# A change to a kernel

A Trainium2 kernel in raw Bass. Each change is traced through the code before it is run; then its result is given, and at the end why.

## The inputs

From the reference program:

~~~python
kernel_name = 'mk_macaron_d4_jaxref_r8_a52e1c'
~~~

The reference program's inputs, by name, type and shape:

~~~text
L0_attn_x: float32 [8, 256, 128]
L0_attn_w_qkv: float32 [128, 384]
L0_attn_w_out: float32 [128, 128]
L0_ffn_wqkv: float32 [2, 128, 1536]
L0_ffn_q_scale: float32 [2, 64]
L0_ffn_k_scale: float32 [2, 64]
L0_ffn_wo: float32 [2, 512, 128]
L0_ffn_ln_g: float32 [2, 128]
L0_ffn_ln_b: float32 [2, 128]
L0_ffn_w1: float32 [2, 128, 682]
L0_ffn_b1: float32 [2, 682]
L0_ffn_w2: float32 [2, 341, 128]
L0_ffn_b2: float32 [2, 128]
L1_attn_w_qkv: float32 [128, 384]
L1_attn_b_qkv: float32 [384]
L1_attn_w_out: float32 [128, 128]
L1_attn_b_out: float32 [128]
L1_ffn_W_fc: float32 [512, 128]
L1_ffn_W_proj: float32 [128, 512]
L2_attn_random_phases: float32 [128]
L2_attn_W_mag: float32 [128, 128]
L2_attn_b_mag: float32 [128]
L2_attn_W_q: float32 [128, 128]
L2_attn_b_q: float32 [128]
L2_attn_ln_g: float32 [512]
L2_attn_ln_b: float32 [512]
L2_attn_W1: float32 [256, 512]
L2_attn_b1: float32 [256]
L2_attn_W2: float32 [128, 256]
L2_attn_b2: float32 [128]
L2_ffn_W: float32 [128, 128]
L2_ffn_b: float32 [128]
L2_ffn_V_r: float32 [128, 32]
L2_ffn_C: float32 [128, 32]
L3_attn_gamma: float32 [128]
L3_attn_w_qkva: float32 [384, 128]
L3_ffn_ln1_g: float32 [128]
L3_ffn_ln1_b: float32 [128]
L3_ffn_ln2_g: float32 [128]
L3_ffn_ln2_b: float32 [128]
L3_ffn_mha_wq: float32 [2, 128, 16, 8]
L3_ffn_mha_bq: float32 [2, 16, 8]
L3_ffn_mha_wk: float32 [2, 128, 16, 8]
L3_ffn_mha_bk: float32 [2, 16, 8]
L3_ffn_mha_wv: float32 [2, 128, 16, 8]
L3_ffn_mha_bv: float32 [2, 16, 8]
L3_ffn_mha_wo: float32 [2, 16, 8, 128]
L3_ffn_mha_bo: float32 [2, 128]
L3_ffn_mha_rw: float32 [128, 2]
L3_ffn_mha_rb: float32 [2]
L3_ffn_ffn_rw: float32 [128, 8]
L3_ffn_ffn_rb: float32 [8]
L3_ffn_fw1: float32 [8, 128, 256]
L3_ffn_fw2: float32 [8, 256, 128]
~~~

## The kernel

This version passes the check below. Parts that the changes do not touch are left out, as marked.

~~~python
from contextlib import ExitStack
import numpy as np
import concourse.bass as bass
from concourse import mybir
F32 = mybir.dt.float32
BF16 = mybir.dt.bfloat16
U32 = mybir.dt.uint32
ALU = mybir.AluOpType
ACT = mybir.ActivationFunctionType
AXX = mybir.AxisListType.X
P = 128
BATCH, SEQ = 8, 256
TOKENS = BATCH * SEQ
CHUNK = 512
NCHUNK = TOKENS // CHUNK
PER = CHUNK // SEQ
# ... lines 17 to 20 left out
INNER = L0_HEADS * L0_DIM
# ... lines 22 to 24 left out
HEADS, KD = 16, P // 16
# ... lines 26 to 28 left out
    at, out = 0, {}
# ... lines 30 to 47 left out
PARTS, STACKS = 3, 4
# ... lines 49 to 64 left out
        self.sem, self.base = sem, base
# ... lines 66 to 69 left out
        self.eng, self.sem, self.n = eng, sem, 0
    def did(self, inst):
        inst.then_inc(self.sem, 1)
        self.n += 1
    def wait_ge(self):
        self.eng.wait_ge(self.sem, self.n)
class Arena:
    def __init__(self, whole, columns):
        self.whole, self.columns, self.used = whole, columns, 0
    def take(self, columns, rows=P):
        at = self.used
# ... lines 81 to 83 left out
    def take_bf16(self, columns, rows=P):
# ... lines 85 to 91 left out
class Kern:
    def __init__(self, nc, ctx, ins, out):
# ... lines 94 to 106 left out
        self.whole = self.sbuf("arena", [P, self.arena_n])
        self.ps = ctx.enter_context(nc.psum_tensor("ps", [P, BANKS, BANK], F32))
        self.scratch = nc.dram_tensor("scratch", (STACKS, 2 * (PARTS + 2), P, SEQ), BF16, kind="Internal").ap()
# ... lines 110 to 119 left out
    def sbuf(self, name, shape, dtype=F32):
# ... lines 121 to 132 left out
    def K(self, name):
        at, n = CONST[name]
        return self.const[:, at:at + n]
    def C(self, name):
        return self.cols[:, COL[name]:COL[name] + 1]
    def wp(self, group, name):
        at, n = W[group][name]
        return self.wt[group][:, at:at + n]
    def mm(self, o, lhsT, rhs, start=True, stop=True):
        return self.nc.tensor.matmul(o, lhsT, rhs, start=start, stop=stop, skip_group_check=True)
# ... lines 143 to 145 left out
        self.arena = k.arena()
    def sig(self, name, per):
        return self.k.flag(name, per)
    def wait_ge(self, eng, flag, n):
        if n > 0:
            eng.wait_ge(flag.sem, flag.at(n))
# ... lines 152 to 161 left out
class Norm(Stage):
    def __init__(self, k, src, dst, eps, sq, sd, scale=None, shift=None):
        super().__init__(k, "norm")
        self.src, self.dst, self.eps, self.sq, self.sd, self.scale, self.shift = src, dst, eps, sq, sd, scale, shift
        self.centered, self.squared, self.summed = self.sig("centered", NCHUNK), self.sig("squared", NCHUNK), self.sig("summed", NCHUNK)
        self.logged, self.inverted = self.sig("logged", NCHUNK), self.sig("inverted", NCHUNK)
        self.done = self.sig("done", NCHUNK)
    def sig(self, name, per):
        return self.k.flag(f"norm_{name}", per)
    def wait_done(self, eng, c):
        self.wait_ge(eng, self.done, c + 1)
    def tensor(self, eng, src_ready=None):
        k, ps = self.k, self.k.ps
        for c in range(NCHUNK + 1):
            if c < NCHUNK:
                if src_ready is not None:
                    src_ready(eng, c)
                k.mm(ps[:, 2 * c, :], k.K("center"), self.src[:, chunk(c)]).then_inc(self.centered.sem, 1)
            if c > 0:
                self.wait_ge(eng, self.squared, c)
                k.mm(ps[:, 2 * c - 1, :], k.K("mean"), self.sq[:, chunk(c - 1)]).then_inc(self.summed.sem, 1)
    def scalar(self, eng):
        k, ps, S = self.k, self.k.ps, self.k.nc.scalar
        S.preload_act_table_set("natural_log_exp_and_others")
        for c in range(NCHUNK + 1):
            if c < NCHUNK:
                self.wait_ge(eng, self.centered, c + 1)
                S.activation(self.sq[:, chunk(c)], ps[:, 2 * c, :], ACT.Square).then_inc(self.squared.sem, 1)
            if c > 0:
                sd = self.sd[:, chunk(c - 1)]
                self.wait_ge(eng, self.summed, c)
                S.activation(sd, ps[:, 2 * c - 1, :], ACT.Ln, bias=k.C(self.eps)).then_inc(self.logged.sem, 1)
                self.wait_ge(eng, self.logged, c)
                S.activation(sd, sd, ACT.Exp, scale=-0.5).then_inc(self.inverted.sem, 1)
    def vector(self, eng, ch):
        k, ps, V = self.k, self.k.ps, self.k.nc.vector
        for c in range(NCHUNK):
            self.wait_ge(eng, self.inverted, c + 1)
            d = self.dst[:, chunk(c)]
            if self.scale is None:
                h = V.tensor_tensor(d, ps[:, 2 * c, :], self.sd[:, chunk(c)], ALU.mult)
            else:
                ch.did(V.scalar_tensor_tensor(d, ps[:, 2 * c, :], k.C(self.scale), self.sd[:, chunk(c)], ALU.mult, ALU.mult))
                ch.wait_ge()
                h = V.tensor_scalar(d, d, k.C(self.shift), None, ALU.add)
# ... lines 207 to 223 left out
class L0Attend(Stage):
    GROUPS, BLOCKS, TILES = 2 * BATCH, 8, 4
    def __init__(self, k, l):
        super().__init__(k, "l0_attend")
        a = self.arena
        self.l, self.w = l, f"L0f{l}"
        self.H = [a.take(CHUNK) for _ in range(2)]
        self.tabs = [a.take(2 * SEQ).rearrange("p (t s) -> p t s", t=2) for _ in range(4)]
# ... lines 232 to 238 stand in the diff
        self.oT = [a.take(4 * SEQ).rearrange("p (j s) -> p j s", j=4) for _ in range(2)]
        self.rn = [a.take(64).rearrange("p (x m) -> p x m", x=4) for _ in range(2)]
        self.mx, self.negm, self.total, self.rinv = ([a.take(8) for _ in range(2)] for _ in range(4))
        C, N, G = NCHUNK, self.BLOCKS * NCHUNK, self.GROUPS
        self.low_shifted, self.high_shifted = self.sig("low_shifted", C), self.sig("high_shifted", C)
# ... lines 244 to 249 stand in the diff
        self.exped, self.inverted, self.scaled, self.turned, self.turn_copied = (
# ... lines 251 to 281 stand in the diff
        self.wait_ge(eng, self.normed, 4 * c)
        for half in range(2):
            for m in range(4):
                o = k.mm(k.ps[32 * m:32 * m + 32, 7, :], k.K("headsum"), self.sq[2 * m + half], start=half == 0, stop=half == 1)
        o.then_inc(self.norm_summed.sem, 1)
    def score(self, eng, G):
        k, ps, mm = self.k, self.k.ps, self.k.mm
        b, g, at = G // 2, G % 2, G // 2 % PER * SEQ
        y = self.y[b // PER % 2]
        self.wait_ge(eng, self.placed, self.BLOCKS * (b // PER) + 4)
# ... lines 292 to 295 left out
        for half in range(2):
            for j in range(4):
                rows = slice(32 * j, 32 * j + 32)
                mm(ps[:, j, 0:P], y[rows, 2 * g + half, at:at + P], y[rows, 4 + 2 * g + half, at:at + P], start=False, stop=half == 1)
        for half in range(2):
            for w in range(2):
                q0 = at + P + w * WINDOW
                for j in range(4):
                    rows = slice(32 * j, 32 * j + 32)
                    o = mm(ps[w * WINDOW:(w + 1) * WINDOW, j, P:SEQ], y[rows, 2 * g + half, q0:q0 + WINDOW], self.keys(y[rows, 4 + 2 * g + half, at:at + SEQ], w),
# ... lines 306 to 310 left out
    def turn(self, eng, q):
        k, G, p = self.k, q // 2, q % 2
        self.wait_ge(eng, self.scaled, q + 1)
        if p:
            self.wait_ge(eng, self.turn_copied, q)
        else:
            self.wait_ge(eng, self.o_copied, G)
        self.wait_ge(eng, self.added, (G - 1) // 2)
        for j in range(2):
            for t in range(2):
                o = k.nc.tensor.transpose(k.ps[:, 6, (2 * j + t) * P:(2 * j + t + 1) * P], self.prob[G % 2][:, 2 * p + j, t, :], k.K("ident"))
        o.then_inc(self.turned.sem, 1)
    def weigh(self, eng, G):
        k, mm = self.k, self.k.mm
        b, g = G // 2, G % 2
        self.wait_ge(eng, self.turn_copied, 2 * G + 2)
        self.wait_ge(eng, self.mixed, 32 * (b + 1))
        va = self.va[b % 3]
        for p in range(2):
            pt = self.probT[(2 * G + p) % 4]
            for x, (t, s0, n) in enumerate(((0, 0, P), (1, 0, WINDOW), (1, WINDOW, WINDOW))):
                for j in range(2):
                    h, at = 4 * g + 2 * p + j, p * SEQ + t * P + s0
                    o = mm(k.ps[L0_DIM * j:L0_DIM * (j + 1), 6, at:at + n], va[:, x, h * L0_DIM:(h + 1) * L0_DIM], pt[:, j, t, s0:s0 + n])
        o.then_inc(self.weighed.sem, 1)
    def sum_heads(self, eng, b):
        k = self.k
        self.wait_ge(eng, self.o_copied, min(2 * b + 3, self.GROUPS))
        for j in range(4):
            o = k.mm(k.ps[:, 6, 0:SEQ], k.wp(self.w, "wo")[:, j * P:(j + 1) * P], self.oT[b % 2][:, j, :], start=j == 0, stop=j == 3)
        o.then_inc(self.summed.sem, 1)
    def tensor(self, eng, ch):
# ... lines 343 to 393 stand in the diff
        rn = self.rn[b // PER % 2]
        if p == 0:
            self.wait_ge(eng, self.topped, G + 1)
        self.wait_ge(eng, self.turned, 2 * (G - 2) + p + 1)
        for j in (2 * p, 2 * p + 1):
            for t in range(2):
                at = 2 * j + t
# ... lines 401 to 457 stand in the diff
        self.k.nc.vector.tensor_copy(self.probT[q % 4].rearrange("p j t s -> p (j t s)"), self.k.ps[:, 6, :]).then_inc(self.turn_copied.sem, 1)
    def invert(self, eng, ch, q):
        G, at = q // 2, q % 2 * 4
        self.wait_ge(eng, self.exped, q + 1)
        self.k.nc.vector.reciprocal(self.rinv[G % 2][:, at:at + 4], self.total[G % 2][:, at:at + 4]).then_inc(self.inverted.sem, 1)
    def shift_high(self, eng, c):
        self.wait_ge(eng, self.valued, self.TILES * (c - 1))
        dv, sv = seqs(self.H[c % 2][64:P, :]), seqs(self.k.X0[64:P, chunk(c)])
        V = self.k.nc.vector
        V.memset(dv[:, :, 0:1], 0.0)
# ... lines 468 to 473 stand in the diff
            for half in range(2):
                tab, col = self.tabs[2 * x + half], k.C(f"L0_{name}s{l}_{half}")
                V.tensor_scalar(tab[:, 0, :], cos, col, None, ALU.mult)
# ... lines 477 to 484 stand in the diff
                self.wait_ge(eng, self.scored, G + 1)
                ch.did(V.tensor_reduce(self.mx[G % 2], ps[:, 0:4, 0:SEQ].rearrange("p j (t s) -> p j t s", t=2), AXX, ALU.max))
                ch.wait_ge()
                V.scalar_tensor_tensor(self.negm[G % 2].rearrange("p (j t) -> p j t", t=2), self.mx[G % 2].rearrange("p (j t) -> p j t", t=2), -1.0, rq,
                                       ALU.mult, ALU.mult).then_inc(self.topped.sem, 1)
            b = self.batch_at(G)
            if b is not None:
# ... lines 492 to 526 stand in the diff
            self.wait_ge(eng, self.spread, PER * c + b + 1)
# ... lines 528 to 538 stand in the diff
        y = self.y[c % 2]
        self.wait_ge(eng, self.rotated, 2 * z + 2)
        self.wait_ge(eng, self.scored, 4 * (c - 1))
        G.tensor_tensor(y[:, i, :], first[:, 0, :], second[:, 1, :], ALU.add).then_inc(self.placed.sem, 1)
        G.tensor_tensor(y[:, i + 1, :], second[:, 0, :], first[:, 1, :], ALU.add).then_inc(self.placed.sem, 1)
    def scale(self, eng, q):
        G, p = q // 2, q % 2
        pr = self.prob[G % 2][:, 2 * p:2 * p + 2].rearrange("p j t s -> p (j t) s")
        rinv = self.rinv[G % 2][:, 4 * p:4 * p + 4].unsqueeze(2).to_broadcast([P, 4, P])
        self.wait_ge(eng, self.inverted, q + 1)
        self.k.nc.gpsimd.tensor_tensor(pr, pr, rinv, ALU.mult).then_inc(self.scaled.sem, 1)
# ... lines 550 to 556 stand in the diff
        for b in range(BATCH):
            va = self.va[b % 3]
            self.wait_ge(eng, self.v_copied, 2 * b + 2)
            self.wait_ge(eng, self.mixed, 32 * b)
            eng.dma_start(va[0:64, 1, :], va[0:64, 2, :]).then_inc(self.mixed.sem, 16)
# ... lines 562 to 580 stand in the diff
        a = self.arena
        self.l, self.w, self.last = l, f"L0f{l}", last
        self.H2, self.N2 = a.take(TOKENS), a.take(TOKENS)
        self.norm = Norm(k, self.H2, self.N2, "eps5", a.take(TOKENS), a.take(TOKENS), f"L0_lg{l}", f"L0_lb{l}")
# ... lines 585 to 589 left out
    def tensor(self, eng, ch):
        k, ps, mm = self.k, self.k.ps, self.k.mm
        w1, w2 = k.wp(self.w, "w1"), k.wp(self.w, "w2")
# ... lines 593 to 613 left out
    def scalar(self, eng, ch):
        k, ps, S = self.k, self.k.ps, self.k.nc.scalar
# ... lines 616 to 618 left out
        for c in range(NCHUNK):
            for j, (at, n) in enumerate(HID_BLOCKS):
# ... lines 621 to 623 left out
                S.activation(self.g[j % 2][0:n, :], ps[0:n, 2 * (j % 2) + 1, :], ACT.Gelu,
                             bias=k.C(f"L0_b1{self.l}_{3 + j}")[0:n, :]).then_inc(self.gelued.sem, 1)
    def vector(self, eng, ch):
        k, ps, V = self.k, self.k.ps, self.k.nc.vector
# ... lines 628 to 630 left out
        for c in range(NCHUNK):
            cs = chunk(c)
            self.wait_ge(eng, self.down, c - 1)
            for j, (at, n) in enumerate(HID_BLOCKS):
                self.wait_ge(eng, self.gelued, 3 * c + j + 1)
                V.scalar_tensor_tensor(self.hh[c % 2][0:n, j * CHUNK:(j + 1) * CHUNK], ps[0:n, 2 * (j % 2), :],
                                       k.C(f"L0_b1{self.l}_{j}")[0:n, :], self.g[j % 2][0:n, :], ALU.add, ALU.mult).then_inc(self.gated.sem, 1)
            self.wait_ge(eng, self.down, c + 1)
            x = V.scalar_tensor_tensor(k.X0[:, cs], ps[:, 4 + c % 2, :], k.C(f"L0_b2{self.l}"), k.X0[:, cs], ALU.add, ALU.add)
# ... lines 640 to 643 left out
class L0Scan(Stage):
    def __init__(self, k):
# ... lines 646 to 652 left out
        self.projected, self.copied = self.sig("projected", 3 * NCHUNK), self.sig("copied", 2 * NCHUNK)
        self.keyed, self.added = self.sig("keyed", 2 * NCHUNK), self.sig("added", NCHUNK)
        self.weighed, self.out, self.done = self.sig("weighed", 2 * NCHUNK), self.sig("out", NCHUNK), self.sig("done", NCHUNK)
    def tensor(self, eng, ch):
        k, ps, mm = self.k, self.k.ps, self.k.mm
# ... lines 658 to 661 left out
        for i, (wn, dn) in enumerate((("kT", "dft_k1"), ("kT", "dft_k2"), ("vT", "dft_v1"), ("vT", "dft_v2"), ("qT", "dft_v1"), ("qT", "dft_v2"))):
            mm(ps[:, i // 4, (i % 4) * P:(i % 4 + 1) * P], k.wp("L0a", wn), k.K(dn))
        mm(ps[:, 1, 2 * P:3 * P], k.K("idft1"), k.wp("L0a", "out"))
        mm(ps[:, 1, 3 * P:4 * P], k.K("idft2"), k.wp("L0a", "out")).then_inc(self.folded.sem, 1)
        self.wait_ge(eng, self.fold_copied, 1)
        for c in range(NCHUNK):
            self.norm.wait_done(eng, max(c, 2))
            for i in range(6):
# ... lines 670 to 676 left out
                if i % 2 == 1:
                    m.then_inc(self.projected.sem, 1)
# ... lines 679 to 684 left out
    def scalar(self, eng, ch):
        k, ps, S = self.k, self.k.ps, self.k.nc.scalar
# ... lines 687 to 690 left out
        for c in range(NCHUNK):
            self.wait_ge(eng, self.projected, 3 * c + 1)
            S.activation(self.k1[:, chunk(c)], ps[:, 0, :], ACT.Copy).then_inc(self.copied.sem, 1)
            S.activation(self.t2[:, chunk(c)], ps[:, 1, :], ACT.Copy).then_inc(self.copied.sem, 1)
    def vector(self, eng, ch):
        k, ps, V = self.k, self.k.ps, self.k.nc.vector
# ... lines 697 to 700 left out
        for c in range(NCHUNK):
# ... lines 702 to 704 left out
            self.wait_ge(eng, self.projected, 3 * c + 2)
# ... lines 706 to 711 left out
            self.wait_ge(eng, self.projected, 3 * c + 3)
# ... lines 713 to 717 left out
        G = self.k.nc.gpsimd
# ... lines 719 to 721 left out
class Spike(Stage):
# ... lines 723 to 729 left out
        self.up, self.relued, self.squared = (self.sig(n, 4 * NCHUNK) for n in ("up", "relued", "squared"))
        self.down, self.copied = self.sig("down", NCHUNK), self.sig("copied", NCHUNK)
    def tensor(self, eng, ch):
        k, ps, mm = self.k, self.k.ps, self.k.mm
# ... lines 734 to 736 left out
        for c in range(NCHUNK):
            self.norm.wait_done(eng, max(c, 1))
            for j in range(4):
                self.wait_ge(eng, self.relued, 4 * c + j - 3)
                mm(ps[:, j, :], k.wp("L1f", "fcT")[:, j * P:(j + 1) * P], self.h[:, chunk(c)]).then_inc(self.up.sem, 1)
# ... lines 742 to 744 left out
            for j in range(4):
                self.wait_ge(eng, self.squared, 4 * c + j + 1)
                m = mm(ps[:, ob, :], k.wp("L1f", "projT")[:, j * P:(j + 1) * P], self.relu[c % 2][:, j * CHUNK:(j + 1) * CHUNK], start=j == 0, stop=j == 3)
            m.then_inc(self.down.sem, 1)
    def scalar(self, eng, ch):
        k, ps, S = self.k, self.k.ps, self.k.nc.scalar
        self.norm.scalar(eng)
        for c in range(NCHUNK):
            self.wait_ge(eng, self.down, c - 1)
            for j in range(4):
# ... lines 755 to 758 left out
                S.activation(r, r, ACT.Square).then_inc(self.squared.sem, 1)
# ... lines 760 to 762 left out
        k, V = self.k, self.k.nc.vector
# ... lines 764 to 779 left out
class SmallHeads(Stage):
    PAIRS, QUADS, LAG = HEADS // 2, HEADS // 4, 25
    STACKS, ROWS = STACKS, KD * len(SLOTS)
    def __init__(self, k, name, group, tag, members, causal):
# ... lines 784 to 787 left out
        self.whole = [a.take(TOKENS) for _ in range(self.STACKS)]
# ... lines 789 to 795 left out
        self.va = [a.take(2 * HEADS * 3 * (KD + 1)).rearrange("p (n d) -> p n d", n=2 * HEADS) for _ in range(3)]
# ... lines 797 to 805 left out
        self.scale = float(1.0 / np.sqrt(np.float32(KD)))
        self.n1 = P if causal else SEQ
        U, H = self.units, HEADS
        self.cleared, self.opened = self.sig("cleared", 1), self.sig("opened", 1)
        self.projected, self.biased, self.low = (self.sig(n, U) for n in ("projected", "biased", "low"))
        self.valued, self.v_copied = self.sig("valued", U), self.sig("v_copied", U)
# ... lines 812 to 823 left out
    def steps(self):
        for s in range(-2 * HEADS, HEADS * (self.units + 2) + 12):
            yield s, s // HEADS, s % HEADS
    def pair_at(self, s):
        g = (s - self.LAG) // 2
        return g if s % 2 and 0 <= g < self.PAIRS * self.units else None
# ... lines 830 to 839 left out
    def heads_tensor(self, eng):
        k_, ps, mm, T, U = self.k, self.k.ps, self.k.mm, self.k.nc.tensor, self.units
        for s, k, i in self.steps():
# ... lines 843 to 845 left out
            if i == 0 and self.is_unit(u):
                self.wait_ge(eng, self.biased, u)
                self.wait_ge(eng, self.v_copied, k)
# ... lines 849 to 855 left out
                o.then_inc(self.projected.sem, 1)
# ... lines 857 to 866 left out
            if i == 5 and self.is_unit(u):
                self.wait_ge(eng, self.raw_copied, u + 1)
                self.wait_ge(eng, self.mx_copied, min(k, U))
                self.wait_ge(eng, self.v_copied, min(k, U))
# ... lines 871 to 875 left out
            if i == 7 and self.is_unit(k):
# ... lines 877 to 882 left out
                o.then_inc(self.valued.sem, 1)
            if i == 9 and self.is_unit(u):
                self.wait_ge(eng, self.scaled, u + 1)
                self.wait_ge(eng, self.v_copied, min(k + 1, U))
# ... lines 887 to 892 left out
            if self.is_unit(k):
                e, q, kk = i % 2, self.q[k % self.STACKS], self.kk[k % self.STACKS]
                rows = slice(64 * e, 64 * e + self.ROWS)
# ... lines 896 to 904 left out
            if g is not None:
                u, x = g // self.PAIRS, g % self.PAIRS
                q, kk, bank = self.q[u % self.STACKS], self.kk[u % self.STACKS], 2 + 2 * (g % 2)
# ... lines 908 to 911 left out
                for t, (st, cnt, at) in enumerate(((0, SEQ, 0), (SEQ - self.n1, self.n1, SEQ))):
                    for e in range(2):
                        rows = slice(64 * e, 64 * e + self.ROWS + PARTS)
# ... lines 915 to 917 left out
            if w is not None:
# ... lines 919 to 922 left out
                if x == 0:
                    self.wait_ge(eng, self.v_copied, u + 1)
# ... lines 925 to 933 left out
    def heads_scalar(self, eng):
        k_, ps, S = self.k, self.k.ps, self.k.nc.scalar
        for s, k, i in self.steps():
# ... lines 937 to 939 left out
            if i == 0 and self.is_unit(u):
                self.wait_ge(eng, self.projected, u + 1)
# ... lines 942 to 952 left out
            if i == 7 and self.is_unit(k):
                self.wait_ge(eng, self.valued, k + 1)
# ... lines 955 to 958 left out
                self.values_scalar(k).then_inc(self.v_copied.sem, 1)
# ... lines 960 to 964 left out
            if g is not None:
                bank, both = 2 + 2 * (g % 2), SEQ + self.n1
                self.wait_ge(eng, self.shifted, g + 1)
                self.wait_ge(eng, self.weighed, (g - 4) // 2 + 1)
                S.activation(self.pt[g % 4][:, :, 0:both], ps[:, bank:bank + 2, 0:both], ACT.Exp, scale=self.scale).then_inc(self.exped.sem, 1)
# ... lines 970 to 975 left out
    def heads_vector(self, eng, ch):
        ps, V = self.k.ps, self.k.nc.vector
        for s, k, i in self.steps():
# ... lines 979 to 991 left out
            if i == 5 and self.is_unit(u):
                self.wait_ge(eng, self.turned, u + 1)
                rows = ps[:, 7, :].rearrange("p (a d) -> p a d", d=32)[:, :, 0:2 * (KD + 1)].rearrange("p a (j d) -> p a j d", j=2)
# ... lines 995 to 997 left out
                V.tensor_tensor(self.ctx.rearrange("p (a j d) -> p a j d", j=2, d=KD), rows[:, :, :, 0:KD],
                                self.rinv.unsqueeze(3).to_broadcast([P, HEADS, 2, KD]), ALU.mult).then_inc(self.scaled.sem, 1)
# ... lines 1000 to 1002 left out
    def heads_gpsimd(self, eng, ch):
        G, U = self.k.nc.gpsimd, self.units
# ... lines 1005 to 1040 left out
    def sync(self, eng):
        U = self.units
        for k in range(-2, U + 1):
# ... lines 1044 to 1051 left out
            if self.is_unit(u):
                i, turn = u % self.STACKS, u // self.STACKS
                scratch, out, stacked = self.k.scratch[i], self.parts_out[i], self.stacked[i]
                self.wait_ge(eng, self.low, u + 1)
                if turn:
                    eng.wait_ge(stacked.sem, stacked.at(16 * self.loads * turn))
                eng.dma_start(scratch[0:2 * PARTS].rearrange("a p s -> p a s"), self.parts).then_inc(out.sem, 16)
                eng.wait_ge(out.sem, out.at(16 * (turn + 1)))
# ... lines 1060 to 1065 left out
                rows = scratch.rearrange("a (r e g) s -> e (a r) (g s)", g=self.PAIRS, e=2)
# ... lines 1067 to 1083 left out
        G = self.k.nc.gpsimd
# ... lines 1085 to 1092 left out
class L1Attend(SmallHeads):
# ... lines 1094 to 1115 left out
    def context_scalar(self, eng, u):
        self.wait_ge(eng, self.summed, u - 1)
        self.k.nc.scalar.activation(self.ctxT[u % 2], self.k.ps[:, 7, 0:SEQ], ACT.Identity, bias=self.k.C("vL1_0")).then_inc(self.ctx_copied.sem, 1)
    def out_tensor(self, b):
        self.k.mm(self.k.ps[:, 7, 0:SEQ], self.k.wp("L1a", "wo"), self.ctxT[b % 2]).then_inc(self.summed.sem, 1)
    def out_vector(self, b):
        X = self.k.X[:, b * SEQ:(b + 1) * SEQ]
        self.k.nc.vector.scalar_tensor_tensor(X, self.k.ps[:, 7, 0:SEQ], self.k.C("L1_bo"), X, ALU.add, ALU.add).then_inc(self.added.sem, 1)
class L2Ffn(Stage):
# ... lines 1125 to 1133 left out
        k, ps, mm = self.k, self.k.ps, self.k.mm
# ... lines 1135 to 1144 left out
    def scalar(self, eng, ch):
        k, ps, S = self.k, self.k.ps, self.k.nc.scalar
# ... lines 1147 to 1151 left out
        for c in range(NCHUNK):
            self.wait_ge(eng, self.up, c + 1)
            S.activation(self.y[:, chunk(c)], ps[:, 2 * c, :], ACT.Identity, bias=self.half_b, scale=0.5).then_inc(self.copied.sem, 1)
    def vector(self, eng, ch):
        k, V = self.k, self.k.nc.vector
# ... lines 1157 to 1166 left out
class L2Attend(Stage):
    def __init__(self, k):
# ... lines 1169 to 1180 left out
        N = NCHUNK
# ... lines 1182 to 1187 left out
        self.centred, self.squared = self.sig("centred", 4 * N), self.sig("squared", 4 * N)
        self.hidden, self.gelued = self.sig("hidden", 2 * N), self.sig("gelued", 2 * N)
    def project(self, eng, c):
        k, ps = self.k, self.k.ps
        self.norm.wait_done(eng, c)
        self.wait_ge(eng, self.sigmoided, c)
        self.wait_ge(eng, self.biased, c)
        k.mm(ps[:, 0, :], k.wp("L2", "magT"), self.h[:, chunk(c)])
        k.mm(ps[:, 1, :], k.wp("L2", "qT"), self.h[:, chunk(c)]).then_inc(self.projected.sem, 1)
    def tensor(self, eng, ch):
        k, ps, mm = self.k, self.k.ps, self.k.mm
# ... lines 1199 to 1207 left out
        for n in range(NCHUNK + 1):
# ... lines 1209 to 1220 left out
            self.wait_ge(eng, self.squared, 4 * (c + 1))
            self.wait_ge(eng, self.rooted, c)
# ... lines 1223 to 1232 left out
            m.then_inc(self.spread.sem, 1)
# ... lines 1234 to 1245 left out
    def scalar(self, eng, ch):
        k, ps, S = self.k, self.k.ps, self.k.nc.scalar
# ... lines 1248 to 1253 left out
        for n in range(NCHUNK + 1):
            c = n - 1
            ctx = self.ctxb[c % 2]
            if n < NCHUNK:
                self.wait_ge(eng, self.projected, n + 1)
                self.wait_ge(eng, self.accumulated, n)
                S.activation(self.mag, ps[:, 0, :], ACT.Sigmoid, bias=k.C("bmag")).then_inc(self.sigmoided.sem, 1)
# ... lines 1261 to 1264 left out
            if n < NCHUNK:
                self.wait_ge(eng, self.accumulated, n + 1)
                S.activation(self.am, self.am, ACT.Sqrt, bias=k.C("eps8")).then_inc(self.am_rooted.sem, 1)
            if c >= 0:
                self.wait_ge(eng, self.summed, c)
                for i in range(4):
                    self.wait_ge(eng, self.centred, 4 * c + i + 1)
                    S.activation(self.sqb[:, i, :], ctx[:, i, :], ACT.Square).then_inc(self.squared.sem, 1)
                self.wait_ge(eng, self.summed, c + 1)
                self.wait_ge(eng, self.spread, c)
                S.activation(self.dev[0:4, :], ps[0:4, 3, 0:P], ACT.Sqrt, bias=k.C("eps5")[0:4, :], scale=0.25).then_inc(self.rooted.sem, 1)
            if n < NCHUNK:
                sines(n + 1, self.rr, self.sq, self.cq)
            if c >= 0:
                self.wait_ge(eng, self.bias_ready, 1)
                self.wait_ge(eng, self.down, c)
                for o in range(2):
                    self.wait_ge(eng, self.hidden, 2 * c + o + 1)
                    S.activation(self.hb[:, o, :], ps[:, 4 + o, :], ACT.Gelu, bias=self.bias1[:, o:o + 1]).then_inc(self.gelued.sem, 1)
    def vector(self, eng, ch):
        k, ps, V = self.k, self.k.ps, self.k.nc.vector
# ... lines 1286 to 1322 left out
        for n in range(NCHUNK + 1):
            c = n - 1
            ctx, old = self.ctxb[n % 2], self.ctxb[c % 2]
            live, hc, oc = n < NCHUNK, self.h[:, chunk(min(n, NCHUNK - 1))], self.h[:, chunk(max(c, 0))]
            if live:
                self.wait_ge(eng, self.projected, n + 1)
                V.tensor_scalar(self.pq, ps[:, 1, :], k.C("bq"), None, ALU.add).then_inc(self.biased.sem, 1)
# ... lines 1330 to 1352 left out
            if c >= 0:
                self.wait_ge(eng, self.rooted, c + 1)
                V.reciprocal(self.dev[0:4, :], self.dev[0:4, :]).then_inc(self.inverted.sem, 1)
# ... lines 1356 to 1358 left out
            if c >= 0:
                self.wait_ge(eng, self.spread, c + 1)
# ... lines 1361 to 1373 left out
            if c >= 0:
                self.wait_ge(eng, self.down, c + 1)
                V.scalar_tensor_tensor(self.total, ps[:, 6, :], k.C("L2_b2"), oc, ALU.add, ALU.add).then_inc(self.added.sem, 1)
# ... lines 1377 to 1379 left out
        G = self.k.nc.gpsimd
# ... lines 1381 to 1387 left out
class L3Scan(Stage):
    def __init__(self, k):
        super().__init__(k, "l3_scan")
        a = self.arena
        self.h, self.sq, self.sd = (a.take(TOKENS) for _ in range(3))
# ... lines 1393 to 1395 left out
        N = NCHUNK
        (self.squared, self.summed, self.rooted, self.scaled, self.projected, self.gated, self.copied, self.opened, self.held) = (self.sig(x, N) for x in (
            "squared", "summed", "rooted", "scaled", "projected", "gated", "copied", "opened", "held"))
    def tensor(self, eng, ch):
        k, ps, mm = self.k, self.k.ps, self.k.mm
        self.norm.tensor(eng)
        self.norm.wait_done(eng, 3)
        for c in range(NCHUNK):
            b = 3 * (c % 2)
            self.wait_ge(eng, self.squared, c + 1)
            self.wait_ge(eng, self.rooted, c)
            mm(ps[:, 7, :], k.K("mean"), self.sq[:, chunk(c)]).then_inc(self.summed.sem, 1)
# ... lines 1408 to 1412 left out
            m.then_inc(self.projected.sem, 1)
    def scalar(self, eng, ch):
        k, ps, S = self.k, self.k.ps, self.k.nc.scalar
        self.norm.scalar(eng)
        for c in range(NCHUNK):
            cs, b = chunk(c), 3 * (c % 2)
            self.norm.wait_done(eng, c)
            S.activation(self.sq[:, cs], self.h[:, cs], ACT.Square).then_inc(self.squared.sem, 1)
            self.wait_ge(eng, self.summed, c + 1)
            S.activation(self.sd[:, cs], ps[:, 7, :], ACT.Sqrt, scale=float(P), bias=k.C("zero")).then_inc(self.rooted.sem, 1)
            self.wait_ge(eng, self.projected, c + 1)
            S.activation(self.gate[:, cs], ps[:, b + 2, :], ACT.Sigmoid).then_inc(self.gated.sem, 1)
            S.activation(self.kv[:, cs], ps[:, b + 1, :], ACT.Copy).then_inc(self.copied.sem, 1)
    def vector(self, eng, ch):
        k, ps, V = self.k, self.k.ps, self.k.nc.vector
# ... lines 1428 to 1431 left out
        for c in range(NCHUNK):
            cs = chunk(c)
            h, sd = self.h[:, cs], self.sd[:, cs]
            self.wait_ge(eng, self.rooted, c + 1)
# ... lines 1436 to 1451 left out
class Router:
    def __init__(self, stage, n, lo, e, probs, rep, mean, small):
        self.s, self.n, self.lo, self.e, self.probs, self.rep, self.mean, self.small = stage, n, lo, e, probs, rep, mean, small
# ... lines 1455 to 1463 left out
    def scalar(self, eng):
        self.s.wait_ge(eng, self.shifted, 1)
        self.s.k.nc.scalar.activation(self.probs, self.probs, ACT.Exp).then_inc(self.exped.sem, 1)
    def vector(self, eng, ch):
        s, k, V, e, mx = self.s, self.s.k, self.s.k.nc.vector, self.e, self.small
# ... lines 1469 to 1497 left out
        mean, small, self.bop = (a.take(BATCH) for _ in range(3))
# ... lines 1499 to 1521 left out
        k, V = self.k, self.k.nc.vector
# ... lines 1523 to 1552 left out
class L3Experts(Stage):
    def __init__(self, k):
# ... lines 1555 to 1560 left out
        mean, self.small = (a.take(BATCH) for _ in range(2))
# ... lines 1562 to 1569 left out
        N = TOP_K * BATCH
# ... lines 1571 to 1574 left out
    def tensor(self, eng, ch):
        k, ps, mm = self.k, self.k.ps, self.k.mm
# ... lines 1577 to 1579 left out
        N = TOP_K * BATCH
# ... lines 1581 to 1598 left out
        k, ps, S = self.k, self.k.ps, self.k.nc.scalar
# ... lines 1600 to 1605 left out
    def vector(self, eng, ch):
        k, ps, V = self.k, self.k.ps, self.k.nc.vector
        E, N = EXPERTS, TOP_K * BATCH
# ... lines 1609 to 1657 left out
    def gpsimd(self, eng, ch):
        G = self.k.nc.gpsimd
        self.wait_ge(eng, self.rows_ready, 1)
        for n in range(TOP_K * BATCH):
            b, x = n // TOP_K, n % TOP_K
            rows = self.row_no[:, x * BATCH + b:x * BATCH + b + 1]
# ... lines 1664 to 1728 left out
                V.tensor_copy(k.ident_b[:], k.K("ident"))
# ... lines 1730 to 1881 left out
~~~

## The check

Each version is built for the chip and then run in the instruction-level simulator with its race detector on. The run must end, and the outputs must be finite and agree with the reference within bounds. A version can fail by a data race, a semaphore race, a deadlock, NaN or inf, wrong values, a read of memory that it has not written, or a refusal by the build. The simulator fills memory that was never written with NaN and refuses most reads of bytes that still belong to an earlier tile.

## Change 1, to the kernel above

~~~diff
--- before.py
+++ after.py
@@ -232,7 +232,8 @@
         self.y = [a.take(self.BLOCKS * CHUNK).rearrange("p (i s) -> p i s", i=self.BLOCKS) for _ in range(2)]
         self.prod = [a.take(2 * CHUNK).rearrange("p (t s) -> p t s", t=2) for _ in range(3)]
         self.sq = [a.take(CHUNK) for _ in range(self.BLOCKS)]
-        self.sums = self.sq[2]
+        small = self.sq[4].rearrange("p (z x m) -> p z x m", x=4, m=16)
+        self.sums, self.norms2, self.trial, self.wide = self.sq[5], small[:, 0], small[:, 1], self.sq[6:8]
         self.va = [a.take(3 * INNER).rearrange("p (x c) -> p x c", x=3) for _ in range(3)]
         self.prob = [a.take(4 * SEQ).rearrange("p (j t s) -> p j t s", j=4, t=2) for _ in range(2)]
         self.probT = [a.take(2 * SEQ).rearrange("p (j t s) -> p j t s", j=2, t=2) for _ in range(4)]
@@ -244,6 +245,7 @@
         self.projected, self.squared, self.rotated, self.placed = (self.sig(n, N) for n in ("projected", "squared", "rotated", "placed"))
         self.norm_summed, self.norm_copied, self.columned = (self.sig(n, C) for n in ("norm_summed", "norm_copied", "columned"))
         self.rooted, self.rn_ready, self.mixed = (self.sig(n, k_) for n, k_ in (("rooted", C), ("rn_ready", C), ("mixed", 32 * BATCH)))
+        self.clamped, self.logged = self.sig("clamped", C), self.sig("logged", C)
         self.widened, self.spread, self.normed = self.sig("widened", BATCH), self.sig("spread", BATCH), self.sig("normed", G)
         self.valued, self.v_copied = self.sig("valued", self.TILES * C), self.sig("v_copied", self.TILES * C)
         self.scored, self.topped, self.weighed, self.o_copied = (self.sig(n, G) for n in ("scored", "topped", "weighed", "o_copied"))
@@ -251,31 +253,40 @@
             self.sig(n, 2 * G) for n in ("exped", "inverted", "scaled", "turned", "turn_copied"))
         self.summed, self.added = self.sig("summed", BATCH), self.sig("added", BATCH)
     def steps(self):
-        for G in range(-4, self.GROUPS + 3):
-            yield G, G // 4 + 1, G % 4
+        return range(-5, self.GROUPS + 3)
+    def pair_at(self, G):
+        return G + 5 if G + 5 < 4 * NCHUNK else None
+    def value_at(self, G):
+        return G + 3 if 0 <= G + 3 < 2 * BATCH else None
+    def normed_at(self, G):
+        return (G + 1) // 4 if G % 4 == 3 and G + 1 < self.GROUPS else None
+    def shifted_at(self, G):
+        return (G + 2) // 4 + 1 if G % 4 == 2 and (G + 2) // 4 + 1 < NCHUNK else None
+    def bank(self, G, at):
+        return 4 + (3 * (G + 5) + at) % 2
+    def read(self, eng, n):
+        self.wait_ge(eng, self.squared, min(n, self.BLOCKS * NCHUNK))
+        self.wait_ge(eng, self.rotated, min(n, self.BLOCKS * NCHUNK))
     def batch_at(self, G):
         return (G - 4) // 2 if G >= 4 and G % 2 == 0 else None
     def live(self, G):
         return 0 <= G < self.GROUPS
-    def project(self, eng, c, i):
-        k, n = self.k, self.BLOCKS * c + i
+    def project(self, eng, G, second):
+        k, z = self.k, self.pair_at(G)
+        n = 2 * z + second
+        c, i = n // self.BLOCKS, n % self.BLOCKS
         if i == 0:
             self.wait_ge(eng, self.low_shifted, c + 1)
             self.wait_ge(eng, self.high_shifted, c + 1)
-        if i < 2:
-            self.wait_ge(eng, self.v_copied, self.TILES * c - 1 + i)
-        else:
-            self.wait_ge(eng, self.squared, n - 1)
-            self.wait_ge(eng, self.rotated, n - 1)
-        k.mm(k.ps[:, 4 + i % 2, :], k.wp(self.w, "qkv")[:, i * P:(i + 1) * P], self.H[c % 2]).then_inc(self.projected.sem, 1)
-    def value(self, eng, c, m):
-        k, at = self.k, m * P
-        if m < 2:
-            self.wait_ge(eng, self.squared, self.BLOCKS * c + 7 + m)
-            self.wait_ge(eng, self.rotated, self.BLOCKS * c + 7 + m)
-        else:
-            self.wait_ge(eng, self.v_copied, self.TILES * c + m - 1)
-        k.mm(k.ps[:, 4 + m % 2, :], self.H[c % 2][:, at:at + P], k.wp(self.w, "qkv")[:, 2 * INNER:3 * INNER]).then_inc(self.valued.sem, 1)
+        self.read(eng, n - (2 if second else 0))
+        self.wait_ge(eng, self.v_copied, z - 1 if second else z - 2)
+        k.mm(k.ps[:, self.bank(G, 1 + second), :], k.wp(self.w, "qkv")[:, i * P:(i + 1) * P], self.H[c % 2]).then_inc(self.projected.sem, 1)
+    def value(self, eng, G):
+        k, v = self.k, self.value_at(G)
+        c, at = v // self.TILES, v % self.TILES * P
+        self.read(eng, 2 * (G + 4) + 1)
+        self.wait_ge(eng, self.v_copied, v - 1)
+        k.mm(k.ps[:, self.bank(G, 0), :], self.H[c % 2][:, at:at + P], k.wp(self.w, "qkv")[:, 2 * INNER:3 * INNER]).then_inc(self.valued.sem, 1)
     def norm_sums(self, eng, c):
         k = self.k
         self.wait_ge(eng, self.squared, self.BLOCKS * (c + 1))
@@ -343,51 +354,45 @@
         k, ps = self.k, self.k.ps
         if self.r < DEPTH:
             eng.wait_ge(k.loaded[self.w], 16)
-        for G, c, r in self.steps():
-            ahead = c < NCHUNK
+        for G in self.steps():
+            c = self.normed_at(G)
             if self.live(G):
                 self.score(eng, G)
             if self.batch_at(G) is not None:
                 self.sum_heads(eng, self.batch_at(G))
-            if r == 2 and ahead:
+            if c is not None:
                 self.norm_sums(eng, c)
-            if ahead and r < 2:
-                self.piece(eng, c, r, 0)
+            if self.value_at(G) is not None:
+                self.value(eng, G)
             if self.live(G - 1):
                 self.turn(eng, 2 * G - 2)
-            if ahead:
-                self.piece(eng, c, r, r < 2)
-            if ahead and r == 2:
+            if c is not None:
                 self.wait_ge(eng, self.norm_copied, c + 1)
                 for x in range(4):
                     o = k.nc.tensor.transpose(ps[:, 7, x * P:(x + 1) * P], self.sums[:, x * P:(x + 1) * P], k.K("ident"))
                 o.then_inc(self.columned.sem, 1)
-            if ahead and r == 3:
+            if self.pair_at(G) is not None:
+                self.project(eng, G, 0)
+            if self.live(G - 1):
+                self.turn(eng, 2 * G - 1)
+            if self.pair_at(G) is not None:
+                self.project(eng, G, 1)
+            if c is not None:
                 self.spread_norms(eng, c, 0)
             if self.live(G - 1):
-                self.turn(eng, 2 * G - 1)
-            if ahead:
-                self.piece(eng, c, r, 2 if r < 2 else 1)
-            if ahead and r == 3:
+                self.weigh(eng, G - 1)
+            if c is not None:
                 self.spread_norms(eng, c, 1)
-            if self.live(G - 1):
-                self.weigh(eng, G - 1)
-            if ahead and r < 2:
-                self.piece(eng, c, r, 3)
     def spread_norms(self, eng, c, b):
         k = self.k
         self.wait_ge(eng, self.widened, PER * c + b + 1)
+        self.wait_ge(eng, self.clamped, c + 1)
         self.wait_ge(eng, self.normed, 2 * (PER * c + b))
         for g in range(2):
             for t in range(2):
                 at, wide = g * SEQ + t * P, (2 * t + g) * P
-                o = k.nc.tensor.transpose(k.ps[:, 7, at:at + P], self.sq[b][:, wide:wide + P], k.K("ident"))
+                o = k.nc.tensor.transpose(k.ps[:, 7, at:at + P], self.wide[b][:, wide:wide + P], k.K("ident"))
         o.then_inc(self.spread.sem, 1)
-    def piece(self, eng, c, r, n):
-        if r < 2:
-            self.project(eng, c, 4 * r + n)
-        else:
-            self.value(eng, c, 2 * (r - 2) + n)
     def exps(self, eng, G, p):
         k, S = self.k, self.k.nc.scalar
         b, g = G // 2, G % 2
@@ -401,57 +406,61 @@
                 o = S.activation(self.prob[G % 2][:, j, t, :], k.ps[:, j, t * P:(t + 1) * P], ACT.Exp, bias=self.negm[G % 2][:, at:at + 1],
                                  scale=rn[:, 2 * (b % PER) + t, 4 * g + j:4 * g + j + 1], accum_out=self.total[G % 2][:, at:at + 1])
         o.then_inc(self.exped.sem, 1)
-    def square(self, eng, c, i):
-        n = self.BLOCKS * c + i
-        self.wait_ge(eng, self.projected, n + 1)
+    def square(self, eng, G, second):
+        n = 2 * self.pair_at(G) + second
+        c, i = n // self.BLOCKS, n % self.BLOCKS
+        self.wait_ge(eng, self.rotated, n + 1)
         self.wait_ge(eng, self.norm_summed, c)
-        self.wait_ge(eng, self.spread, PER * c)
-        self.k.nc.scalar.activation(self.sq[i], self.k.ps[:, 4 + i % 2, :], ACT.Square).then_inc(self.squared.sem, 1)
+        if i >= 4:
+            self.wait_ge(eng, self.spread, PER * c)
+        self.k.nc.scalar.activation(self.sq[i], self.k.ps[:, self.bank(G, 1 + second), :], ACT.Square).then_inc(self.squared.sem, 1)
     def shift_low(self, eng, c):
         self.wait_ge(eng, self.valued, self.TILES * (c - 1))
         shift_scalar(self.k.nc.scalar, self.k.X0[:, chunk(c)], self.H[c % 2], slice(0, CHUNK)).then_inc(self.low_shifted.sem, 1)
     def scalar(self, eng, ch):
         k, ps, S = self.k, self.k.ps, self.k.nc.scalar
+        S.preload_act_table_set("natural_log_exp_and_others")
         self.shift_low(eng, 0)
-        for G, c, r in self.steps():
-            ahead = c < NCHUNK
-            if ahead and r == 2:
+        for G in self.steps():
+            c = self.normed_at(G)
+            if c is not None:
                 self.wait_ge(eng, self.norm_summed, c + 1)
                 S.activation(self.sums, ps[:, 7, :], ACT.Copy).then_inc(self.norm_copied.sem, 1)
             if self.live(G):
                 self.exps(eng, G, 0)
-            if ahead and r < 2:
-                self.square(eng, c, 4 * r)
-                self.square(eng, c, 4 * r + 1)
+            if c is not None:
+                rn = self.rn[c % 2]
+                self.wait_ge(eng, self.clamped, c + 1)
+                S.activation(rn, self.norms2, ACT.Ln, bias=k.C("zero")).then_inc(self.logged.sem, 1)
+                self.wait_ge(eng, self.logged, c + 1)
+                S.activation(rn, rn, ACT.Exp, scale=-0.5).then_inc(self.rooted.sem, 1)
             if self.live(G):
                 self.exps(eng, G, 1)
-            if ahead and r == 2:
-                self.wait_ge(eng, self.columned, c + 1)
-                rows = ps[:, 7, :].rearrange("p (x m d) -> p x m d", x=4, m=4)[:, :, :, 0:4]
-                S.activation(self.rn[c % 2].rearrange("p x (m d) -> p x m d", m=4), rows, ACT.Sqrt, bias=k.C("zero")).then_inc(self.rooted.sem, 1)
+            if self.pair_at(G) is not None:
+                self.square(eng, G, 0)
             if self.live(G - 1):
                 b, g = (G - 1) // 2, (G - 1) % 2
                 self.wait_ge(eng, self.weighed, G)
                 self.wait_ge(eng, self.summed, b - 1)
                 S.activation(self.oT[b % 2][:, 2 * g:2 * g + 2, :], ps[:, 6, :].rearrange("p (j s) -> p j s", j=2), ACT.Copy).then_inc(self.o_copied.sem, 1)
-            if ahead and r < 2:
-                self.square(eng, c, 4 * r + 2)
-                self.square(eng, c, 4 * r + 3)
-            if r == 3 and c + 1 < NCHUNK:
-                self.shift_low(eng, c + 1)
-    def rotate(self, eng, c, i):
-        n = self.BLOCKS * c + i
+            if self.pair_at(G) is not None:
+                self.square(eng, G, 1)
+            if self.shifted_at(G) is not None:
+                self.shift_low(eng, self.shifted_at(G))
+    def rotate(self, eng, G, second):
+        n = 2 * self.pair_at(G) + second
+        i = n % self.BLOCKS
         self.wait_ge(eng, self.projected, n + 1)
-        self.wait_ge(eng, self.squared, n + 1)
         self.wait_ge(eng, self.placed, 2 * ((n - 3) // 2 + 1))
-        x = self.k.ps[:, 4 + i % 2, :].rearrange("p (b s) -> p b s", b=PER).unsqueeze(1).to_broadcast([P, 2, PER, SEQ])
+        x = self.k.ps[:, self.bank(G, 1 + second), :].rearrange("p (b s) -> p b s", b=PER).unsqueeze(1).to_broadcast([P, 2, PER, SEQ])
         tab = self.tabs[2 * (i // 4) + i % 2].unsqueeze(2).to_broadcast([P, 2, PER, SEQ])
         self.k.nc.vector.tensor_tensor(self.prod[n % 3].rearrange("p t (b s) -> p t b s", b=PER), x, tab, ALU.mult).then_inc(self.rotated.sem, 1)
-    def value_copy(self, eng, c, m):
-        b = PER * c + m // 2
-        self.wait_ge(eng, self.valued, self.TILES * c + m + 1)
+    def value_copy(self, eng, G):
+        v = self.value_at(G)
+        b = v // 2
+        self.wait_ge(eng, self.valued, v + 1)
         self.wait_ge(eng, self.weighed, 2 * (b - 2))
-        self.k.nc.vector.tensor_copy(self.va[b % 3][:, 2 * (m % 2), :], self.k.ps[:, 4 + m % 2, :]).then_inc(self.v_copied.sem, 1)
+        self.k.nc.vector.tensor_copy(self.va[b % 3][:, 2 * (v % 2), :], self.k.ps[:, self.bank(G, 0), :]).then_inc(self.v_copied.sem, 1)
     def turn_copy(self, eng, q):
         self.wait_ge(eng, self.turned, q + 1)
         self.wait_ge(eng, self.weighed, (q - 4) // 2 + 1)
@@ -468,6 +477,9 @@
         V.tensor_copy(dv[:, :, 1:SEQ], sv[:, :, 0:SEQ - 1]).then_inc(self.high_shifted.sem, 1)
     def vector(self, eng, ch):
         k, ps, V, l = self.k, self.k.ps, self.k.nc.vector, self.l
+        if self.r == 0:
+            ch.did(V.memset(k.whole[:, 1024:4096], 0.0))
+            ch.wait_ge()
         self.shift_high(eng, 0)
         for x, name in enumerate("qk"):
             cos, sin = k.K(f"cos_{name}"), k.K(f"sin_{name}")
@@ -477,8 +489,8 @@
                 t = V.tensor_scalar(tab[:, 1, :], sin, col, -1.0 if half else 1.0, ALU.mult, ALU.mult)
         ch.did(t)
         ch.wait_ge()
-        for G, c, r in self.steps():
-            ahead = c < NCHUNK
+        for G in self.steps():
+            c = self.normed_at(G)
             if self.live(G):
                 b, g = G // 2, G % 2
                 rq = self.rn[b // PER % 2][:, 2 * (b % PER):2 * (b % PER) + 2, 4 * g:4 * g + 4].rearrange("p t j -> p j t")
@@ -492,35 +504,41 @@
                 bs = slice(b * SEQ, (b + 1) * SEQ)
                 self.wait_ge(eng, self.summed, b + 1)
                 V.tensor_tensor(k.X0[:, bs], k.X0[:, bs], ps[:, 6, 0:SEQ], ALU.add).then_inc(self.added.sem, 1)
-            if ahead and r < 2:
-                self.read_piece(eng, c, r, 0)
             if self.live(G - 1):
                 self.turn_copy(eng, 2 * G - 2)
-            if ahead:
-                self.read_piece(eng, c, r, r < 2)
+            if self.value_at(G) is not None:
+                self.value_copy(eng, G)
+            if c is not None:
+                rows = ps[:, 7, :].rearrange("p (x m d) -> p x m d", x=4, m=4)[:, :, :, 0:4]
+                self.wait_ge(eng, self.columned, c + 1)
+                V.tensor_scalar(self.norms2.rearrange("p x (m d) -> p x m d", m=4), rows, 1e-24, None, ALU.max).then_inc(self.clamped.sem, 1)
+            if self.live(G - 1):
+                self.turn_copy(eng, 2 * G - 1)
             if self.live(G):
                 self.invert(eng, ch, 2 * G)
-            if ahead and r == 3:
-                self.norm_keys(eng, c, 0)
-            if self.live(G - 1):
-                self.turn_copy(eng, 2 * G - 1)
-            if ahead:
-                self.read_piece(eng, c, r, 2 if r < 2 else 1)
+            if c is not None:
+                self.refine(eng, ch, c)
+            if self.pair_at(G) is not None:
+                self.rotate(eng, G, 0)
             if self.live(G):
                 self.invert(eng, ch, 2 * G + 1)
-            if ahead and r < 2:
-                self.read_piece(eng, c, r, 3)
-            if ahead and r == 3:
+            if c is not None:
+                self.norm_keys(eng, c, 0)
+            if self.pair_at(G) is not None:
+                self.rotate(eng, G, 1)
+            if c is not None:
                 self.norm_keys(eng, c, 1)
-            if ahead and r == 2:
-                rn = self.rn[c % 2].rearrange("p x m -> p (x m)")
-                self.wait_ge(eng, self.rooted, c + 1)
-                ch.did(V.tensor_scalar(rn, rn, 1e-12, None, ALU.max))
-                ch.wait_ge()
-                V.reciprocal(rn, rn).then_inc(self.rn_ready.sem, 1)
-            if r == 3 and c + 1 < NCHUNK:
-                self.shift_high(eng, c + 1)
+            if self.shifted_at(G) is not None:
+                self.shift_high(eng, self.shifted_at(G))
         self.wait_ge(eng, self.rn_ready, NCHUNK)
+    def refine(self, eng, ch, c):
+        V, rn, s, t = self.k.nc.vector, self.rn[c % 2], self.norms2, self.trial
+        self.wait_ge(eng, self.rooted, c + 1)
+        ch.did(V.scalar_tensor_tensor(t, s, -0.5, rn, ALU.mult, ALU.mult))
+        ch.wait_ge()
+        ch.did(V.tensor_tensor(t, t, rn, ALU.mult))
+        ch.wait_ge()
+        V.scalar_tensor_tensor(rn, t, 1.5, rn, ALU.add, ALU.mult).then_inc(self.rn_ready.sem, 1)
     def norm_keys(self, eng, c, b):
         for g in range(2):
             kb = self.y[c % 2][:, 4 + 2 * g:6 + 2 * g, b * SEQ:(b + 1) * SEQ]
@@ -528,11 +546,6 @@
             self.wait_ge(eng, self.placed, self.BLOCKS * (c + 1))
             sp = self.k.ps[:, 7, g * SEQ:(g + 1) * SEQ].unsqueeze(1).to_broadcast([P, 2, SEQ])
             self.k.nc.vector.tensor_tensor(kb, kb, sp, ALU.mult).then_inc(self.normed.sem, 1)
-    def read_piece(self, eng, c, r, n):
-        if r < 2:
-            self.rotate(eng, c, 4 * r + n)
-        else:
-            self.value_copy(eng, c, 2 * (r - 2) + n)
     def place(self, eng, z):
         G, c, i = self.k.nc.gpsimd, z // 4, 2 * (z % 4)
         first, second = self.prod[(2 * z) % 3], self.prod[(2 * z + 1) % 3]
@@ -550,7 +563,7 @@
     def widen(self, eng, c, b):
         self.wait_ge(eng, self.rn_ready, c + 1)
         self.wait_ge(eng, self.norm_summed, c + 1)
-        wide = self.sq[b].rearrange("p (t h d) -> p t h d", t=2, d=32)
+        wide = self.wide[b].rearrange("p (t h d) -> p t h d", t=2, d=32)
         rk = self.rn[c % 2][:, 2 * b:2 * b + 2, 8:16].unsqueeze(3).to_broadcast([P, 2, 8, 32])
         self.k.nc.gpsimd.tensor_copy(wide, rk).then_inc(self.widened.sem, 1)
     def sync(self, eng):
@@ -562,19 +575,17 @@
             eng.dma_start(va[64:P, 1, :], va[64:P, 0, :]).then_inc(self.mixed.sem, 16)
         self.wait_ge(eng, self.mixed, 32 * BATCH)
     def gpsimd(self, eng, ch):
-        for G, c, r in self.steps():
-            ahead = c < NCHUNK
-            if ahead and r == 3:
+        for G in self.steps():
+            c = self.normed_at(G)
+            if self.live(G):
+                self.scale(eng, 2 * G)
+            if c is not None:
                 self.widen(eng, c, 0)
                 self.widen(eng, c, 1)
-            if ahead and r < 2:
-                self.place(eng, 4 * c + 2 * r)
-            if self.live(G):
-                self.scale(eng, 2 * G)
-            if ahead and r < 2:
-                self.place(eng, 4 * c + 2 * r + 1)
             if self.live(G):
                 self.scale(eng, 2 * G + 1)
+            if self.pair_at(G) is not None:
+                self.place(eng, self.pair_at(G))
 class L0Glu(Stage):
     def __init__(self, k, l, last):
         super().__init__(k, "l0_glu")
~~~

### Trace

1. Hunks in order.
- `__init__`: `sums` moves from `sq[2]` to `sq[5]`; `norms2` and `trial` are 64-column views of `sq[4]`; `wide` is the list `sq[6:8]`.
- New flags `clamped` and `logged`, 4 counts each.
- `steps` becomes G = -5..18, with helpers `pair_at`, `value_at`, `normed_at`, `shifted_at`, `bank`, `read`. `project` and `value` get new banks in {4,5} and new waits.
- `tensor`: reordered; `spread_norms` adds a `clamped` wait and reads `wide`; `piece` is removed.
- `scalar`: table preload, Ln/Exp in place of Sqrt, `square` now waits on `rotated`.
- `rotate`, `value_copy`: new indices; `rotate` no longer waits on `squared`.
- `vector`: a memset of `k.whole[:, 1024:4096]` when `self.r == 0`; clamp, `refine`, reordered steps; `read_piece` is removed.
- `widen` writes `wide`; `gpsimd` is reordered.

2. Shapes. `sq[4]` has 512 columns; `(z x m)` with x=4, m=16 gives z=8, so `small[:, 0]` is [P,4,16], the shape of `rn`. `wide[b]` has 512 = 2·8·32 columns. No `take` is added, so space does not grow. The clamp reads one PSUM tensor on VectorE and writes SBUF fp32; `refine` is SBUF only. The operands are legal.

3. Counts. Pairs z = 0..15 run at G = -5..10, two projections each: 32 = N. Values v = 0..15 run at G = -3..12: 16. `normed_at` gives c = 0,1,2,3 at G = -1,3,7,11. `shifted_at` gives 1,2,3 at G = -2,2,6, and chunk 0 is shifted before the loop: 4. All match the flags.

4. Banks. With base s=3(G+5)%2, a step uses value s, first 1-s, second s; the next step flips s.
- Value at G overwrites the previous step's first, n=2(G+4). `self.read(eng, 2 * (G + 4) + 1)` covers that.
- First overwrites the previous second, 2z-1; `read(n)` with n=2z covers it.
- Second overwrites this step's value v=z-2; `v_copied` >= z-1 covers it. At G=-4, where no value exists, second (n=3, bank 5) overwrites n=0: `read(1)` covers it.
- Tail: at G=11 v=14 overwrites n=30, read(31). At G=12 v=15 overwrites n=31, and `min(33,32)`=32 covers it.

Both `squared` and `rotated` are demanded, so the two readers are done before each overwrite.

5. Can VectorE and ScalarE meet in one bank, since `rotate` dropped its `squared` wait? `square` now has `self.wait_ge(eng, self.rotated, n + 1)`, so the order is rotate, then square. `rotated` also implies `projected`. Up to G=11 a value copy and the preceding square lie in different banks, the square of the previous first having been awaited by `value`; at G=12 `value` awaits all 32. Closed.

6. Bank 7. Order per chunk: `norm_sums` (waits `normed` 4c), ScalarE copy (`norm_summed`), transposes (`norm_copied`), VectorE clamp (`columned`), `spread_norms` (`clamped`), `norm_keys` (`spread`), second spread (`normed` 2(2c+1)). Each handover has a wait; the new clamp read is guarded against the spread write by `self.wait_ge(eng, self.clamped, c + 1)`.

7. `sq` reuse. Does a square of chunk c+1 overwrite `norms2`, `trial`, `sums` or `wide` while they live? Those sit in indices 4..7; `if i >= 4: self.wait_ge(eng, self.spread, PER * c)` holds such squares until both spreads of the previous chunk. Spread follows `widened`, which follows `rn_ready`, which follows `refine`. Squares 0..3 need only `norm_summed` >= c, present. In the other direction, the writes to `sums`, `norms2` and `wide` follow `norm_summed` c+1, after TensorE has read all of `sq`.

8. `rn`. Ln writes it, `logged` is awaited, Exp runs in place, `rooted` starts `refine`; each of the first two VectorE steps there is followed by `ch.wait_ge()`. The last, in place on `rn`, raises `rn_ready`. The later VectorE read `rq` has no direct wait on `rn_ready`; `norm_keys` on the same queue waits on `spread`, which needs `widened`, which needs `rn_ready`, so the write has completed. `exps` waits on `topped`. For reuse at c+2, `clamped` descends from `normed` 4(c+2), past the earlier widen, and it covers the earlier `exps` too, since VectorE's `invert` waited on `exped` before the clamp.

9. Values. s >= 1e-24, Ln is finite, exp(-0.5·ln s) <= 1e12. `t` = -0.5·s·r², and (t+1.5)·r is one Newton step for 1/sqrt(s). The floor matches max(sqrt, 1e-12). The Trainium skill's activation page places exp and ln together in `natural_log_exp_and_others`, with Copy as filler; `Norm` already uses Square there.

10. Deadlock at G=-1 (c=0, z=4, v=2). `squared` 8 came from z=3 at G=-2. ScalarE copies sums, TensorE transposes, VectorE has already copied v=2 and clamps, ScalarE does Ln/Exp, VectorE refines. Project n=8 needs shifts 2 (made at G=-2), read(8) and `v_copied` 2. Project n=9 needs read(7) and `v_copied` 3. VectorE rotates n=8; Pool widens; spread(0,0); `norm_keys(0,0)` with `placed` 8 from z=3; spread(0,1) with `normed` 2; rotate n=9 needs `placed` 8; place z=4 needs `rotated` 10. No cycle.

11. Middle trip G=3 (c=1, z=8, v=6, live 3 and 2). `turn(4)` needs `scaled` 5 and `o_copied` 2, from step 2. The clamp needs the transposes, which need only the ScalarE copy. `turn(5)` needs `turn_copied` 5, which VectorE does ahead of the clamp; project n=16 before it needs read(16), from step 2. `invert(6)` needs `exped` 7, issued before Ln. Pool runs `scale(6)`, the widens, then `scale(7)`; `invert(7)` precedes `norm_keys(1,0)` and needs `exps(3,1)`, which needs `turned` 4. `weigh(2)` needs `turn_copied` 6 and `mixed` 64. Spread(1,1) needs `normed` 6. Rotate n=17 needs `placed` 16, from z=7 at step 2. Place z=8 needs `scored` 4, from `score(3)`. It runs through.

12. H and va. Shift 2 at G=2 overwrites H[0] after `valued` 4; values of chunk 0 ended at G=0 and its projections came earlier on TensorE, where matmuls complete in order. Shift 3 at G=6 needs `valued` 8, v=7 at G=4. `va` for b=4 (v=8, G=5) needs `weighed` 4, made at step 4. `weigh(14)` at G=15 needs v=15 from G=12.
X0: `shift_low(3)` at G=6 reads batches 6 and 7 while `added` touches batches 0 and 1. Disjoint.

13. Tail G=11: c=3, no pair, v=14. `norm_sums(3)` needs `squared` 32, from z=15 at G=10. `score(12)` at G=12 then finds the keys normed. Batch 7 is summed at G=18, the last step.

14. The memset. If the arena starts at column 0, H takes 0..1023, the tables 1024..3071 and `y[0]` 3072 onward. VectorE writes the tables after `ch.wait_ge()`. Pool writes `y[0]` after `rotated`, a VectorE signal raised later. Is anything older alive there at `r == 0`? The arena set-up and the start of the first stage are left out; within this stage no other engine reaches those columns earlier. H and X0 are not covered. Nothing printed conflicts.

15. Weighing. The riskiest accesses are the `wide`/`norms2` reuse inside `sq`, closed by the `spread` wait for i >= 4, and the alternating banks, closed by `read` and the `v_copied` counts. What remains open is the memset's neighbour in the left-out prelude and whether the semaphore pool has room for two more flags. No fault follows from the printed lines; the forecast is a pass.

Verdict before the run: it passes the check (chance of passing: 77 in 100).

### Result

The version read memory that it had not written, or went out of bounds.

~~~text
RuntimeError: Attempt to read data for sbuf tensor arena (id: 24) accessed memory that's uninitialized
~~~

## Trying a fix

The message names the tensor, `arena`, but no instruction or column. `steps` starts at G = -5. In Python -5 % 4 is 3, and G + 1 = -4 is below `self.GROUPS`, so the new `normed_at` returns -4 // 4 = -1, not None. Every engine then runs a norm for chunk -1. In `norm_sums` the waits `4 * c` and `self.BLOCKS * (c + 1)` are -4 and 0, which `wait_ge` skips, so TensorE reads `self.sq` before any square. ScalarE's Ln on `norms2` and Pool's `widen` are unguarded likewise, and the extra increments break the later counts. The repair must give exactly chunks 0 to 3. A lower bound in the helper serves all four engines at once. `shifted_at` has no such slip: its first hit is G = -2.

~~~diff
--- before.py
+++ after.py
@@ -260,5 +260,5 @@
         return G + 3 if 0 <= G + 3 < 2 * BATCH else None
     def normed_at(self, G):
-        return (G + 1) // 4 if G % 4 == 3 and G + 1 < self.GROUPS else None
+        return (G + 1) // 4 if G % 4 == 3 and 0 <= G + 1 < self.GROUPS else None
     def shifted_at(self, G):
         return (G + 2) // 4 + 1 if G % 4 == 2 and (G + 2) // 4 + 1 < NCHUNK else None
~~~

With the bound, G = -5 gives None and G = -1, 3, 7, 11 give chunks 0 to 3. The first norm then waits for eight squares, and `clamped`, `logged`, `rooted` and the rest each count 4. No space or semaphore is added. The remaining risk is a fault that the early stop hid: the memset of `k.whole[:, 1024:4096]` against left-out start-up code, or the new bank order. The printed waits close the latter, so a pass is likely. Chance of passing: 82 in 100.

The patched version passed the check.

The run confirms that the bound cures the fault, adding no wait and giving up nothing of the change; the patched version was not run on a chip. The run does not show which read came first. Two statements need correction. "Every engine then runs a norm for chunk -1" leaves out `sync`, which never calls `normed_at`. "`rooted` and the rest each count 4" is false for `widened` and `spread`, which count 8, and `normed`, which counts 16.

## Why change 1 failed

A wait protects a read only where its count is positive, since `wait_ge` acts under `if n > 0`. Before the change `steps` began at G = -4 and yielded `G // 4 + 1`, which is 0 there, so no round had a negative chunk.

A chip would be harmed too, by the code (not run). The phantom round raises `norm_summed`, `norm_copied`, `columned`, `clamped`, `rooted` and `rn_ready` once each, so the waits of each real chunk for c + 1 on these flags are met a round early, and the bank 7 and `rn` handovers lose their order.

The trace in hindsight. Step 3 went wrong. It states that "`normed_at` gives c = 0,1,2,3 at G = -1,3,7,11" and "All match the flags", though step 1 had already put the first step at G = -5. The negative start was never substituted into `G % 4 == 3`. The norm flags that `C` sizes receive five increments where it is 4. The neighbour `value_at` carries `0 <= G + 3`; `normed_at` had no such bound until the patched version.

Steps 6, 7 and 8 inherited the error. Their handovers rest mainly on waits for c + 1, which is 0 in the phantom round and skipped, and which stale increments satisfy afterwards. Step 9's bound on s likewise assumes that the clamp always precedes `Ln`; for c = -1 nothing orders them. Step 10 began its trace at G = -1, so the first trip was never traced.

Step 15's "No fault follows from the printed lines" is false as well: `steps`, `normed_at` and `wait_ge` are all printed. Its claim that the `spread` wait closes the reuse inside `sq` fails with step 7, since the phantom round raises `spread` twice. The memset that steps 14 and 15 left open is still in the patched version, which passed.

To carry over. When a change turns loop conditions into helper functions over a range that starts below zero, evaluate each helper at the first index with Python's modulo and floor division, and count its increments against the flag. Look also at waits that are skipped for counts of zero or less.
